# A change to a kernel

A Trainium2 kernel in Tile for eight cores. Each change is traced through the code before it is run; then its result is given, and at the end why.

## The reference

~~~python
import numpy as np
import jax
import jax.numpy as jnp
def _softmax(x, axis=-1):
    return jax.nn.softmax(x, axis=axis)
def _gelu(x):
    return jax.nn.gelu(x, approximate=True)
def _silu(x):
    return jax.nn.silu(x)
def _sigmoid(x):
    return jax.nn.sigmoid(x)
def _layernorm(x, axis=-1, eps=1e-05):
    m = jnp.mean(x, axis=axis, keepdims=True)
    v = jnp.var(x, axis=axis, keepdims=True)
    return (x - m) / jnp.sqrt(v + eps)
def _scatter_add(tgt, idx, src, axis=0):
    return tgt.at[idx].add(src)
def _segment_sum(src, seg, n):
    return jax.ops.segment_sum(src, seg, n)
kernel_name = 'mk_seq_preln_d1_jaxref_r8_a25577'
def setup_float32(seed: int=0):
    np.random.seed(seed)
    _w = jnp.asarray
    def _L0_attn_setup():
        import jax, jax.numpy as jnp
        import numpy as np
        import math
        D_MODEL = 256
        N_HEADS = 16
        D_HEAD = 128
        BATCH = 2
        SEQ = 256
        key = jax.random.key(0)
        ks = jax.random.split(key, 5)
        std = 0.02
        x = jax.random.normal(ks[0], (BATCH, SEQ, D_MODEL), dtype=jnp.float32)
        W_Q = std * jax.random.normal(ks[1], (N_HEADS, D_HEAD, D_MODEL), dtype=jnp.float32)
        W_K = std * jax.random.normal(ks[2], (N_HEADS, D_HEAD, D_MODEL), dtype=jnp.float32)
        W_V = std * jax.random.normal(ks[3], (N_HEADS, D_HEAD, D_MODEL), dtype=jnp.float32)
        W_O = std * jax.random.normal(ks[4], (N_HEADS, D_MODEL, D_HEAD), dtype=jnp.float32)
        return {'x': x, 'W_Q': W_Q, 'W_K': W_K, 'W_V': W_V, 'W_O': W_O}
    _L0_attn_in = _L0_attn_setup()
    def _L0_ffn_setup():
        import jax, jax.numpy as jnp
        import numpy as np
        LN_EPS = 1e-05
        Q_EPS = 1e-05
        def ternary_quantize(w):
            scale = jnp.mean(jnp.abs(w))
            return jnp.clip(jnp.round(w / (scale + Q_EPS)), -1.0, 1.0)
        def layernorm(x, gamma, beta):
            mu = jnp.mean(x, axis=-1, keepdims=True)
            var = jnp.mean(jnp.square(x - mu), axis=-1, keepdims=True)
            return (x - mu) * jax.lax.rsqrt(var + LN_EPS) * gamma + beta
        key = jax.random.key(0)
        k_x, k_w = jax.random.split(key)
        B, S, D_IN, D_OUT = (4, 256, 256, 256)
        x = jax.random.normal(k_x, (B, S, D_IN), dtype=jnp.float32)
        std = np.sqrt(2.0 / D_OUT).astype(np.float32)
        weight = jax.random.normal(k_w, (D_OUT, D_IN), dtype=jnp.float32) * std
        bias = jnp.zeros((D_OUT,), dtype=jnp.float32)
        ln_gamma = jnp.ones((D_IN,), dtype=jnp.float32)
        ln_beta = jnp.zeros((D_IN,), dtype=jnp.float32)
        return {'x': x, 'weight': weight, 'bias': bias, 'ln_gamma': ln_gamma, 'ln_beta': ln_beta}
    _L0_ffn_in = _L0_ffn_setup()
    _d = {'L0_attn_x': _L0_attn_in['x'], 'L0_attn_W_Q': _L0_attn_in['W_Q'], 'L0_attn_W_K': _L0_attn_in['W_K'], 'L0_attn_W_V': _L0_attn_in['W_V'], 'L0_attn_W_O': _L0_attn_in['W_O'], 'L0_ffn_weight': _L0_ffn_in['weight'], 'L0_ffn_bias': _L0_ffn_in['bias'], 'L0_ffn_ln_gamma': _L0_ffn_in['ln_gamma'], 'L0_ffn_ln_beta': _L0_ffn_in['ln_beta']}
    _x0 = _d['L0_attn_x']
    _d['L0_attn_x'] = jax.random.normal(jax.random.fold_in(jax.random.key(0), 1), (2, 1024, 256), dtype=_x0.dtype)
    del _x0
    return _d
def reference_float32(L0_attn_x, L0_attn_W_Q, L0_attn_W_K, L0_attn_W_V, L0_attn_W_O, L0_ffn_weight, L0_ffn_bias, L0_ffn_ln_gamma, L0_ffn_ln_beta):
    def _L0_attn_ref(x, W_Q, W_K, W_V, W_O):
        import jax, jax.numpy as jnp
        import numpy as np
        import math
        D_MODEL = 256
        N_HEADS = 16
        D_HEAD = 128
        BATCH = 2
        SEQ = 256
        d_head = W_Q.shape[1]
        seq_len = x.shape[1]
        scale = 1.0 / math.sqrt(d_head)
        q = jnp.einsum('bsd,hed->bhse', x, W_Q)
        k = jnp.einsum('bsd,hed->bhse', x, W_K)
        v = jnp.einsum('bsd,hed->bhse', x, W_V)
        scores = jnp.einsum('bhse,bhme->bhsm', q, k) * scale
        causal = jnp.triu(jnp.ones((seq_len, seq_len), dtype=bool), k=1)
        scores = jnp.where(causal, jnp.float32(-1000000000.0), scores)
        pattern = jax.nn.softmax(scores, axis=-1)
        z = jnp.einsum('bhsm,bhme->bhse', pattern, v)
        out = jnp.einsum('bhse,hde->bsd', z, W_O)
        return out
    def _L0_ffn_ref(x, weight, bias, ln_gamma, ln_beta):
        import jax, jax.numpy as jnp
        import numpy as np
        LN_EPS = 1e-05
        Q_EPS = 1e-05
        def ternary_quantize(w):
            scale = jnp.mean(jnp.abs(w))
            return jnp.clip(jnp.round(w / (scale + Q_EPS)), -1.0, 1.0)
        def layernorm(x, gamma, beta):
            mu = jnp.mean(x, axis=-1, keepdims=True)
            var = jnp.mean(jnp.square(x - mu), axis=-1, keepdims=True)
            return (x - mu) * jax.lax.rsqrt(var + LN_EPS) * gamma + beta
        xn = layernorm(x, ln_gamma, ln_beta)
        w_q = ternary_quantize(weight)
        return jnp.einsum('bsi,oi->bso', xn, w_q) + bias
    x = L0_attn_x
    x = x + _L0_attn_ref(_layernorm(x, axis=-1), L0_attn_W_Q, L0_attn_W_K, L0_attn_W_V, L0_attn_W_O)
    x = x + _L0_ffn_ref(_layernorm(x, axis=-1), L0_ffn_weight, L0_ffn_bias, L0_ffn_ln_gamma, L0_ffn_ln_beta)
    return x
_drawn_inputs = setup_float32
def setup_float32(seed=0):
    import zlib
    import numpy as np
    out = dict(_drawn_inputs(seed))
    spreads = {'L0_ffn_bias': (0.0, 0.8), 'L0_ffn_ln_gamma': (1.0, 0.2), 'L0_ffn_ln_beta': (0.0, 0.1)}
    factors = {'L0_attn_W_Q': 8.0, 'L0_attn_W_K': 8.0}
    for name, (base, spread) in spreads.items():
        noise = np.random.default_rng([zlib.crc32(name.encode()), seed]).standard_normal(out[name].shape)
        drawn = base * np.exp(spread * noise) if base else spread * noise
        out[name] = jnp.asarray(drawn.astype(out[name].dtype))
    for name, factor in factors.items():
        out[name] = (out[name] * factor).astype(out[name].dtype)
    return out
def setup_inputs():
    return {k: jnp.asarray(v).astype(jnp.bfloat16) for k, v in setup_float32(0).items()}
def reference(**inputs):
    out = reference_float32(**{k: v.astype(jnp.float32) for k, v in inputs.items()})
    return jax.tree.map(lambda v: v.astype(jnp.bfloat16), out)
~~~

## The kernel

This version passes the check below. Parts that the changes do not touch are left out, as marked.

~~~python
import concourse.bass as bass
import concourse.tile as tile
from concourse import mybir
from concourse.masks import make_identity
ACT = mybir.ActivationFunctionType
ALU = mybir.AluOpType
AX = mybir.AxisListType
ET = mybir.EngineType
BF = mybir.dt.bfloat16
F32 = mybir.dt.float32
SCALE = 128.0 ** -0.5
GROUPS = [list(range(8))]
VS = 130
GUARD = 2.0 ** -47
CH = {
    "H": (512, 512, [(0,), (1,), (2,), (3,), (4,), (5, 7), (6,)]),
    "M": (256, 256, [(0, 1), (2, 3)]),
    "L": (0, 256, [(0, 1)]),
}
class Op:
    def __init__(self, name, engs, deps, prio, fn, acq=None, rel=None, lat=200, ready=0.0):
        self.name, self.engs, self.deps, self.prio, self.fn = name, engs, [d for d in deps if d], prio, fn
        self.acq, self.rel, self.lat, self.ready = acq, rel, lat, ready
        self.done = None
class Plan:
    def __init__(self, slots):
        self.ops, self.free = [], dict(slots)
    def op(self, *a, **k):
        o = Op(*a, **k)
        self.ops.append(o)
        return o
    def run(self):
        todo = sorted(self.ops, key=lambda o: o.prio)
        busy, events, t = {}, [], 0.0
        while todo:
            started = True
            while started:
                started = False
                for o in todo:
                    if o.ready > t or any(d.done is None or d.done > t for d in o.deps):
                        continue
                    if o.acq and self.free[o.acq] == 0:
                        continue
                    engs = [(d, e) for e, d in o.engs.items() if busy.get(e, 0.0) <= t]
                    if not engs:
                        continue
                    dur, e = min(engs)
                    busy[e] = t + dur
                    o.done = t + dur + o.lat
                    if o.acq:
                        self.free[o.acq] -= 1
                    if o.rel:
                        events.append((o.done, o.rel))
                    o.fn(e)
                    todo.remove(o)
                    started = True
                    break
            later = [v for v in busy.values() if v > t] + [v for v, _ in events if v > t]
            later += [o.ready for o in todo if o.ready > t]
            later += [o.done for o in self.ops if o.done is not None and o.done > t]
            assert later or not todo, [o.name for o in todo]
            if not later:
                break
            t = min(later)
            for ev in [v for v in events if v[0] <= t]:
                self.free[ev[1]] += 1
                events.remove(ev)
        return t
def input_shard_spec():
    return {}
def kernel(tc, ins, outs):
    nc = tc.nc
    out = outs[0]
    pid = nc.partition_id()
    with tc.sbuf_pool(name="keep", bufs=1) as kp:
        flag = kp.tile([1, 1], mybir.dt.int32, name="flag")
        attend(tc, ins, out, pid, flag)
        unsafe = nc.values_load(flag[0:1, 0:1], min_val=0, max_val=1)
    with tc.If(unsafe != 0, preferred_fallthrough_block=False):
        exact(tc, ins, out)
def attend(tc, ins, out, pid, flag):
    nc = tc.nc
    x = ins["L0_attn_x"]
    wq, wk, wv, wo = (ins["L0_attn_" + n] for n in ("W_Q", "W_K", "W_V", "W_O"))
    wf = ins["L0_ffn_weight"]
    b = pid % 2
    g = pid // 2
    with (
        tc.sbuf_pool(name="const", bufs=1) as cp,
        tc.sbuf_pool(name="work", bufs=2) as wp,
        tc.sbuf_pool(name="pt", bufs=40) as pp,
        tc.psum_pool(name="ps_s", bufs=3) as pss,
        tc.psum_pool(name="ps_z", bufs=2) as psz,
        tc.psum_pool(name="ps_m", bufs=3) as psm,
        tc.manual_schedule(engines={ET.PE, ET.Activation, ET.DVE, ET.Pool, ET.SP}),
    ):
        nc.scalar.preload_act_table_set("natural_log_exp_and_others")
        xs = cp.tile([128, 8, 256], BF, name="xs")
        xr = x[:, :, :].rearrange("b (t p) d -> p (b t) d", p=128)
        def load_x(eng, i):
            eng.dma_start(out=xs[:, 2 * i:2 * i + 2, :], in_=xr[:, bass.ds(b * 8 + 2 * i, 2), :])
        wn = {n: cp.tile([128, 4, 256], BF, name="wn_" + n) for n in "kqv"}
        won = cp.tile([128, 4, 2, 128], BF, name="won")
        def load_w(eng, n, w):
            eng.dma_start(out=wn[n][:], in_=w[bass.ds(g * 4, 4), :, :].rearrange("h e d -> e h d"))
# ... lines 106 to 113 left out
        wfn = cp.tile([128, 2, 256], BF, name="wfn")
        nc.sync.dma_start(out=wfn[:], in_=wf[:, :].rearrange("(m p) i -> p m i", p=128))
        gam = cp.tile([128, 2], BF, name="gam")
        bet = cp.tile([128, 2], BF, name="bet")
        bia = cp.tile([1, 256], BF, name="bia")
        nc.sync.dma_start(out=gam[:], in_=ins["L0_ffn_ln_gamma"][:].rearrange("(m p) -> p m", p=128))
        nc.sync.dma_start(out=bet[:], in_=ins["L0_ffn_ln_beta"][:].rearrange("(m p) -> p m", p=128))
        nc.sync.dma_start(out=bia[:], in_=ins["L0_ffn_bias"][:].unsqueeze(0))
        xown = {}
        for c, (t0, n, _) in CH.items():
            T = n // 8
            xown[c] = cp.tile([2 * T, 256], BF, name="xown" + c)
            for bb in range(2):
                nc.sync.dma_start(out=xown[c][bb * T:(bb + 1) * T, :], in_=x[bb, bass.ds(pid * T + t0, T), :])
        dum = cp.tile([128, 512], BF, name="dum")
        nc.vector.memset(dum[:], 0.0)
        eps = cp.tile([128, 1], F32, name="eps")
        nc.vector.memset(eps[:], 1e-5)
        ident = cp.tile([128, 128], BF, name="ident")
        make_identity(nc, ident[:])
        ones = cp.tile([128, 128], BF, name="ones")
        nc.gpsimd.memset(ones[:], 1.0)
        ones32 = cp.tile([128, 128], F32, name="ones32")
        nc.gpsimd.memset(ones32[:], 1.0)
        va = cp.tile([128, 8, 4, VS], BF, name="va")
        nc.gpsimd.memset(va[:, :, :, 128:129], GUARD)
        wT = {n: cp.tile([128, 2, 4, 128], BF, name="wT_" + n) for n in "kqv"}
        woT = cp.tile([128, 4, 2, 128], BF, name="woT")
        xnT = cp.tile([128, 2, 1024], BF, name="xnT")
        kT = cp.tile([128, 4, 1024], BF, name="kT")
        qT = cp.tile([128, 4, 1024], BF, name="qT")
        zT = cp.tile([128, 4, 1024], BF, name="zT")
        xoT = {c: cp.tile([128, 2, CH[c][1] // 4], BF, name="xoT" + c) for c in CH}
        send = {c: cp.tile([128, 8, 2, CH[c][1] // 8], BF, name="send" + c) for c in CH}
        recv = {c: cp.tile([128, 2, 8, CH[c][1] // 8], BF, name="recv" + c) for c in CH}
        every = {c: cp.tile([CH[c][1] // 4, 8, 256], BF, name="every" + c) for c in CH}
        wqT = cp.tile([128, 2, 256], BF, name="wqT")
        wgT = cp.tile([128, 2, 256], BF, name="wgT")
        bias_bc = cp.tile([128, 256], F32, name="bias_bc")
        nws_bc = cp.tile([128, 256], F32, name="nws_bc")
        thr = cp.tile([128, 2], F32, name="thr")
        plan = Plan({"mm": 3, "s": 3, "z": 2})
        T = {}
        def mm(shape, dt=F32):
            return psm.tile(shape, dt, name="mm", tag="mm")
        def copy(e, o, i):
            (nc.vector.tensor_copy if e == "D" else nc.scalar.copy)(o, i)
        PC = 0.53
        def pe(name, cols, deps, prio, fn, acq=None, ready=0.0, n=1):
            return plan.op(name, {"P": cols * PC + 20}, deps, prio, lambda e: fn(), acq=acq, ready=ready, lat=215)
        def evac(name, cols, deps, prio, fn, rel="mm", two=False, only=None):
            d = {"D": (cols / (2 if two else 1) + 64) / 0.96, "A": (cols + 62) / 1.2}
            return plan.op(name, {k: v for k, v in d.items() if only is None or k in only}, deps, prio, fn,
                           rel=rel, lat=165)
        def dve(name, dur, deps, prio, fn, **k):
            return plan.op(name, {"D": dur}, deps, prio, lambda e: fn(), lat=150, **k)
        def act(name, dur, deps, prio, fn, **k):
            return plan.op(name, {"A": dur}, deps, prio, lambda e: fn(), lat=175, **k)
        def pool(name, dur, deps, prio, fn, **k):
            return plan.op(name, {"O": dur}, deps, prio, lambda e: fn(), lat=k.pop("lat", 150), **k)
        def dummies():
            for _ in range(2):
                d = mm([128, 512])
                for _ in range(4):
                    nc.tensor.matmul(d[:], dum[:, 0:128], dum[:], start=True, stop=True)
        pe("dummies", 6400, [], 0, dummies)
        def w_transpose(n, prio, ready):
            def f():
                T["w", n] = mm([128, 8, 128], BF)
                for d in range(2):
                    for h in range(4):
                        nc.tensor.transpose(T["w", n][:, d * 4 + h, :], wn[n][:, h, d * 128:(d + 1) * 128], ident[:])
            o = pe("wt" + n, 1100, [], prio, f, acq="mm", ready=ready)
            return evac("wte" + n, 1024, [o], prio + 1,
                        lambda e: copy(e, wT[n][:].rearrange("p d h e -> p (d h) e"), T["w", n][:]), two=True)
        def wo_transpose(prio, ready):
            def f():
                T["wo"] = mm([128, 8, 128], BF)
                for h in range(4):
                    for m in range(2):
                        nc.tensor.transpose(T["wo"][:, h * 2 + m, :], won[:, h, m, :], ident[:])
            o = pe("wto", 1100, [], prio, f, acq="mm", ready=ready)
            def ev(e):
                d = woT[:].rearrange("p h m e -> p (h m) e")
                if e == "D":
                    nc.vector.tensor_scalar(d, T["wo"][:], GUARD, None, ALU.mult)
                else:
                    nc.scalar.mul(d, T["wo"][:], GUARD)
            return evac("wtoe", 1024, [o], prio + 1, ev, two=True)
        def ln_pair(i, prio, ready):
            st = wp.tile([128, 2, 6], F32, name="st", bufs=4)
            mv = wp.tile([128, 2, 2], F32, name="mv", bufs=4)
            rs = wp.tile([128, 2], F32, name="rs", bufs=4)
            xn = wp.tile([128, 2, 256], BF, name="xn", bufs=4)
            nb = wp.tile([128, 1], F32, name="nb", bufs=4)
            def f_st():
                for j in range(2):
                    nc.vector.bn_stats(st[:, j, :], xs[:, 2 * i + j, :])
            def f_ag():
                for j in range(2):
                    nc.vector.bn_aggr(mv[:, j, :], st[:, j, :])
            a = dve(f"st{i}", 670, [], prio, f_st, ready=ready)
            a = dve(f"ag{i}", 150, [a], prio, f_ag)
            a = act(f"ln{i}", 188, [a], prio, lambda: nc.scalar.activation(rs[:], mv[:, :, 1], ACT.Ln, bias=eps[:]))
            a = act(f"ex{i}", 95, [a], prio, lambda: nc.scalar.activation(rs[:], rs[:], ACT.Exp, scale=-0.5))
            c = dve(f"nb{i}", 70, [a], prio, lambda: nc.vector.scalar_tensor_tensor(
                nb[:], mv[:, 0, 0:1], -1.0, rs[:, 0:1], ALU.mult, ALU.mult))
            x1 = dve(f"xn{i}1", 256, [a], prio, lambda: nc.vector.tensor_scalar(
                xn[:, 1, :], xs[:, 2 * i + 1, :], mv[:, 1, 0:1], rs[:, 1:2], ALU.subtract, ALU.mult))
            x0 = act(f"xn{i}0", 493, [c], prio, lambda: nc.scalar.activation(
                xn[:, 0, :], xs[:, 2 * i, :], ACT.Identity, bias=nb[:], scale=rs[:, 0:1]))
            def f_t():
                T["x", i] = mm([128, 2, 2, 128], BF)
                for j in (1, 0):
                    for d in range(2):
                        nc.tensor.transpose(T["x", i][:, d, j, :], xn[:, j, d * 128:(d + 1) * 128], ident[:])
            o = pe(f"xt{i}", 600, [x0, x1], prio, f_t, acq="mm")
            return evac(f"xte{i}", 512, [o], prio, lambda e: copy(
                e, xnT[:, :, i * 256:(i + 1) * 256].rearrange("p d (j t) -> p d j t", j=2), T["x", i][:]), two=True)
        def proj(n, h, hf, deps, prio):
            dst = kT if n == "k" else qT
            def f():
                T[n, h, hf] = mm([128, 512])
                for d in range(2):
                    nc.tensor.matmul(T[n, h, hf][:], wT[n][:, d, h, :], xnT[:, d, hf * 512:(hf + 1) * 512],
                                     start=(d == 0), stop=(d == 1))
            o = pe(f"proj{n}{h}{hf}", 1024, deps, prio, f, acq="mm")
            return evac(f"proje{n}{h}{hf}", 512, [o], prio,
                        lambda e: copy(e, dst[:, h, hf * 512:(hf + 1) * 512], T[n, h, hf][:]))
        def vproj(t, deps, prio):
            def f():
                T["v", t] = mm([128, 4, 128])
                for d in range(2):
                    nc.tensor.matmul(T["v", t][:].rearrange("p h e -> p (h e)"), xnT[:, d, t * 128:(t + 1) * 128],
                                     wT["v"][:, d, :, :].rearrange("p h e -> p (h e)"),
                                     start=(d == 0), stop=(d == 1))
            o = pe(f"v{t}", 1024, deps, prio, f, acq="mm")
            return evac(f"ve{t}", 512, [o], prio, lambda e: copy(e, va[:, t, :, 0:128], T["v", t][:]))
        loc, pdone = {}, {}
        def scores(h, c, i, deps, prio):
            t0, nq, groups = CH[c]
            ms = groups[i]
            cols, col, diag = [], 0, []
            for m in ms:
                q0 = max(t0, m * 128)
                cols.append((m, col, q0, t0 + nq - q0))
                if m * 128 >= t0:
                    diag.append(col)
                col += t0 + nq - q0
            def f():
                s = T["s", h, c, i] = pss.tile([128, 512], F32, name="s")
                p = T["p", h, c, i] = pp.tile([128, 768], BF, name="p")
                for m, co, q0, n in cols:
                    loc[h, c, m] = (p, co, q0)
                    nc.tensor.matmul(s[:, co:co + n], kT[:, h, m * 128:(m + 1) * 128],
                                     qT[:, h, q0:q0 + n], start=True, stop=True)
            def f_e():
                nc.scalar.activation(T["p", h, c, i][:, 0:col], T["s", h, c, i][:, 0:col], ACT.Exp, scale=SCALE)
            def f_m():
                p = T["p", h, c, i]
                k = len(diag)
                st = diag[1] - diag[0] if k > 1 else 128
                ap = p[:, diag[0]:diag[0] + k * st].rearrange("p (k n) -> p k n", k=k)[:, :, 0:128]
                nc.gpsimd.affine_select(ap, ap, pattern=[[0, k], [1, 128]], compare_op=ALU.is_ge,
                                        fill=0.0, base=0, channel_multiplier=-1)
            o = pe(f"s{h}{c}{i}", col, deps, prio, f, acq="s")
            o = plan.op(f"e{h}{c}{i}", {"A": (col + 62) / 1.2}, [o], prio, lambda e: f_e(), rel="s", lat=175)
            if diag:
                o = pool(f"m{h}{c}{i}", 350 if len(diag) > 1 else 245, [o], prio, f_m)
            for m in ms:
                pdone[h, c, m] = o
        def pv(h, c, jj, deps, prio):
            j0 = CH[c][0] // 128 + jj * 2
            def f():
                zp = T["z", h, c, jj] = psz.tile([128, 2, 256], F32, name="zp")
                for k in range(2):
                    j = j0 + k
                    for m in range(j + 1):
                        p, col, q0 = loc[h, c, m]
                        o = col + j * 128 - q0
                        nc.tensor.matmul(zp[:, k, 0:129], p[:, o:o + 128], va[:, m, h, 0:129],
                                         start=(m == 0), stop=(m == j))
            r = wp.tile([128, 2], F32, name="r", bufs=16)
            z = wp.tile([128, 2, 128], BF, name="z", bufs=16)
            def f_z(e):
                zp = T["z", h, c, jj]
                if e == "D":
                    nc.vector.tensor_tensor(z[:], zp[:, :, 0:128], r[:].unsqueeze(2).to_broadcast([128, 2, 128]),
                                            ALU.mult)
                else:
                    for k in range(2):
                        nc.scalar.activation(z[:, k, :], zp[:, k, 0:128], ACT.Copy, scale=r[:, k:k + 1])
            def f_t():
                pt = T["zt", h, c, jj] = mm([128, 256], BF)
                for k in range(2):
                    nc.tensor.transpose(pt[:, k * 128:(k + 1) * 128], z[:, k, :], ident[:])
            ms = range(j0 + 2)
            o = pe(f"pv{h}{c}{jj}", 131 * (2 * j0 + 3), deps + [pdone[h, c, m] for m in ms], prio, f, acq="z")
            rc = dve(f"rc{h}{c}{jj}", 77, [o], prio, lambda: nc.vector.reciprocal(r[:], T["z", h, c, jj][:, :, 128]))
            o = plan.op(f"zn{h}{c}{jj}", {"D": 335, "A": 520}, [rc], prio, f_z, rel="z", lat=170)
            o = pe(f"zt{h}{c}{jj}", 256, [o], prio - 1, f_t, acq="mm")
            t0 = CH[c][0] + jj * 256
            return evac(f"zte{h}{c}{jj}", 256, [o], prio - 1,
                        lambda e: copy(e, zT[:, h, t0:t0 + 256], T["zt", h, c, jj][:]), two=True)
        def oproj(c, m, zdeps, prio):
            t0, n, _ = CH[c]
            def part(hs):
                def f():
                    if hs[0] == 0:
                        T["o", c, m] = mm([128, 8, n // 8])
                    for h in hs:
                        nc.tensor.matmul(T["o", c, m][:].rearrange("p s t -> p (s t)"), woT[:, h, m, :],
                                         zT[:, h, t0:t0 + n], start=(h == 0), stop=(h == 3))
                return f
            groups = [(0, 1, 2, 3)] if c == "H" else [(0, 1, 2), (3,)]
            o = None
            for gr in groups:
                o = pe(f"o{c}{m}{gr[0]}", n * len(gr), [o] + [d for h in gr for d in zdeps[h]], prio, part(gr),
                       acq="mm" if gr[0] == 0 else None)
            return evac(f"oe{c}{m}", n, [o], prio, lambda e: copy(e, send[c][:, :, m, :], T["o", c, m][:]))
        def ffn_prep(prio, ready):
            wab = wp.tile([128, 1], F32, name="wab", bufs=1)
            up = wp.tile([128, 512], BF, name="up", bufs=1)
            dn = wp.tile([128, 512], BF, name="dn", bufs=1)
            gamf = wp.tile([128, 2], F32, name="gamf", bufs=1)
            betb = wp.tile([128, 2, 128], BF, name="betb", bufs=1)
            a = dve("wab", 602, [], prio, lambda: nc.vector.tensor_reduce(
                wab[:], wfn[:].rearrange("p m i -> p (m i)"), AX.X, ALU.add, apply_absolute_value=True), ready=ready)
            def f1():
                T["f1"] = mm([128, 1])
                nc.tensor.matmul(T["f1"][:], ones32[:], wab[:], start=True, stop=True)
            a = pe("f1", 200, [a], prio, f1, acq="mm")
            def thr_():
                nc.vector.tensor_scalar(thr[:, 0:1], T["f1"][:], 0.5 / 65536, 0.5e-5, ALU.mult, ALU.add)
                nc.vector.tensor_scalar(thr[:, 1:2], T["f1"][:], -0.5 / 65536, -0.5e-5, ALU.mult, ALU.add)
            a = dve("thr", 140, [a], prio, thr_, rel="mm")
            def f2():
                T["f2"] = mm([128, 2, 2, 128], BF)
                for i in range(2):
                    for m in range(2):
                        nc.tensor.transpose(T["f2"][:, i, m, :], wfn[:, m, i * 128:(i + 1) * 128], ident[:])
            t = pe("f2", 600, [a], prio, f2, acq="mm")
            def tern():
                pf = T["f2"][:].rearrange("p i m o -> p (i m o)")
                nc.vector.tensor_scalar(up[:], pf, thr[:, 0:1], None, ALU.is_gt)
                nc.vector.tensor_scalar(dn[:], pf, thr[:, 1:2], None, ALU.is_lt)
# ... lines 360 to 367 left out
            def f3():
                psb = T["f3"] = mm([128, 2, 256])
                for i in range(2):
                    nc.tensor.matmul(psb[:, 0, :], betb[:, i, :], wqT[:, i, :], start=(i == 0), stop=False)
                nc.tensor.matmul(psb[:, 0, :], ones[0:1, :], bia[:], start=False, stop=True)
                for i in range(2):
                    nc.tensor.matmul(psb[:, 1, :], ones[:], wgT[:, i, :], start=(i == 0), stop=(i == 1))
            a = pe("f3", 1500, [k] + w, prio, f3, acq="mm")
            a1 = dve("bias", 330, [a], prio, lambda: nc.vector.tensor_copy(bias_bc[:], T["f3"][:, 0, :]))
            a2 = dve("nws", 330, [a, a1], prio, lambda: nc.vector.tensor_scalar(
                nws_bc[:], T["f3"][:, 1, :], -1.0, None, ALU.mult), rel="mm")
            return [a1, a2] + w
        def xown_transpose(c, prio, ready):
            n = CH[c][1] // 4
            def f():
                T["xo", c] = mm([128, 2, n], BF)
                for m in range(2):
                    nc.tensor.transpose(T["xo", c][:, m, :], xown[c][:, m * 128:(m + 1) * 128], ident[0:n, 0:n])
            o = pe("xo" + c, 2 * n + 250, [], prio, f, acq="mm", ready=ready)
            return evac("xoe" + c, 2 * n, [o], prio, lambda e: copy(e, xoT[c][:], T["xo", c][:]), two=True)
        def exchange1(c, deps, prio):
            def f():
                with tc.collective(replica_groups=GROUPS, shared_outs=[recv[c][:]], sems=1, stream="a" + c) as cc:
                    (s,) = cc.sems
                    inc = cc.remote_dma_broadcast_einops(recv[c][:], send[c][:], remote_sem=s,
                                                         rearrange="R P S m t -> S P m R t")
                    cc.wait_inc(s, inc, acquire=[recv[c][:]])
            return pool("x1" + c, 100, deps, prio, f, lat=2500)
        def tail(c, deps, prio):
            n = CH[c][1] // 4
            rv = recv[c][:].rearrange("p m (g b) t -> p g m (b t)", b=2)
            slots = [xoT[c][:]] + [rv[:, gg] for gg in range(4)]
            def f_px():
                px = T["px", c] = psz.tile([n, 2, 128], F32, name="zp")
                for m in range(2):
                    for k, sl in enumerate(slots):
                        nc.tensor.matmul(px[:, m, :], sl[:, m], ident[:], start=(k == 0), stop=(k == 4))
            def f_py():
                py = T["py", c] = mm([n, 256])
                for m in range(2):
                    for k, sl in enumerate(slots):
                        nc.tensor.matmul(py[:], sl[:, m], wgT[:, m, :], start=(m + k == 0), stop=(m == 1 and k == 4))
            st = wp.tile([n, 6], F32, name="st2" + c)
            mv = wp.tile([n, 2], F32, name="mv2" + c)
            rs = wp.tile([n, 1], F32, name="rs2" + c)
            rb = wp.tile([n, 256], F32, name="rb" + c)
            t = wp.tile([n, 256], F32, name="t" + c)
            y = wp.tile([n, 256], BF, name="y" + c)
            flat = lambda: T["px", c][:].rearrange("p m o -> p (m o)")
            a = pe("px" + c, 1400, deps, prio, f_px, acq="z")
            k = pe("py" + c, 2600, deps, prio + 1, f_py, acq="mm")
            s1 = dve("bn" + c, 335, [a], prio, lambda: nc.vector.bn_stats(st[:], flat()))
            s2 = dve("ba" + c, 75, [s1], prio, lambda: nc.vector.bn_aggr(mv[:], st[:]))
            l1 = act("ln" + c, 188, [s2], prio, lambda: nc.scalar.activation(
                rs[:], mv[:, 1:2], ACT.Ln, bias=eps[0:n, :]))
            l2 = act("ex" + c, 95, [l1], prio, lambda: nc.scalar.activation(rs[:], rs[:], ACT.Exp, scale=-0.5))
            d = dve("rb" + c, 335, [a], prio + 1, lambda: nc.vector.tensor_tensor(
                rb[:], flat(), bias_bc[0:n, :], ALU.add), rel="z")
            e = dve("t" + c, 395, [k, s2], prio, lambda: nc.vector.scalar_tensor_tensor(
                t[:], nws_bc[0:n, :], mv[:, 0:1], T["py", c][:], ALU.mult, ALU.add), rel="mm")
            f = dve("y" + c, 395, [e, d, l2], prio, lambda: nc.vector.scalar_tensor_tensor(
                y[:], t[:], rs[:], rb[:], ALU.mult, ALU.add))
            def f_x():
                t0, nn, _ = CH[c]
                tt = nn // 8
                with tc.collective(replica_groups=GROUPS, shared_outs=[every[c][:]], sems=1, stream="g" + c) as cc:
                    (s,) = cc.sems
                    inc = cc.remote_dma_broadcast_einops(every[c][:], y[:], remote_sem=s, repeat="R p f -> S p R f")
                    cc.wait_inc(s, inc, acquire=[every[c][:]])
            o = pool("x2" + c, 100, [f], prio, f_x, lat=2800)
            def f_s(bb):
                t0, nn, _ = CH[c]
                tt = nn // 8
                eng = nc.sync if bb == 0 or c != "L" else nc.scalar
                eng.dma_start(out=out[bb, t0:t0 + nn, :].rearrange("(s t) f -> t s f", t=tt),
                              in_=every[c][bb * tt:(bb + 1) * tt, :, :])
            def f_c():
                if c == "H":
                    T["bad"] = mm([1, 8])
                nc.tensor.matmul(T["bad"][:], ones[0:n, 0:1], every[c][:, :, 0], start=(c == "H"), stop=(c == "L"))
            checks.append(plan.op("chk" + c, {"P": 60}, [o] + checks, prio, lambda e: f_c(), lat=215))
            for bb in range(2):
                plan.op(f"st{c}{bb}", {"A" if bb and c == "L" else "SP": 400}, [o], prio, lambda e, bb=bb: f_s(bb))
        R0 = 3600.0
        kx = [ln_pair(i, 10 + i, R0 + 400 * i) for i in range(2)]
# ... lines 453 to 456 left out
        K = {(0, 0): proj("k", 0, 0, [wk_e] + kx[:2], 32)}
        K[0, 1] = proj("k", 0, 1, [wk_e] + kx[2:], 33)
        Q = {(0, 1): proj("q", 0, 1, [wq_e] + kx[2:], 34)}
        kdep = lambda h, c, i: [Q[h, 1 if c == "H" else 0]] + [K[h, hf] for hf in {m // 4 for m in CH[c][2][i]}]
        ve = [vproj(t, [wv_e, kx[t // 2]], 140 + t) for t in range(8)]
        wo_e = wo_transpose(360, R0 + 5000)
        Z = {}
        for h in range(4):
# ... lines 465 to 467 left out
            if h < 3:
                for hf in range(2):
                    K[h + 1, hf] = proj("k", h + 1, hf, [wk_e] + kx[2 * hf:2 * hf + 2], base + 30 + hf)
                Q[h + 1, 1] = proj("q", h + 1, 1, [wq_e] + kx[2:], base + 32)
            for jj in range(2):
                Z[h, "H", jj] = pv(h, "H", jj, ve[:6 + 2 * jj], base + 50 + 2 * jj)
            Q[h, 0] = proj("q", h, 0, [wq_e] + kx[:2], base + 60)
        fp = ffn_prep(290, R0 + 5500)
        xo = {c: xown_transpose(c, 390, R0 + 9000) for c in CH}
        for h in range(4):
            for c, base in (("M", 500), ("L", 600)):
                for i in range(len(CH[c][2])):
                    scores(h, c, i, kdep(h, c, i), base + 10 * h + i)
                Z[h, c, 0] = pv(h, c, 0, ve[:4 if c == "M" else 2], base + 10 * h + 5)
        checks = []
        for c, prio in (("H", 470), ("M", 570), ("L", 670)):
            zd = {h: [Z[h, c, jj] for jj in range(2 if c == "H" else 1)] for h in range(4)}
            oe = [oproj(c, m, zd, prio + m) for m in range(2)]
            xe = exchange1(c, oe, prio)
            tail(c, [xe, xo[c]] + fp, prio + 110 if c != "L" else prio)
        finite = wp.tile([1, 8], F32, name="finite")
        def f_flag():
            nc.vector.tensor_scalar(finite[:], T["bad"][:], 0.0, 0.0, ALU.mult, ALU.not_equal)
            nc.vector.tensor_reduce(flag[:], finite[:], AX.X, ALU.max)
        dve("flag", 300, checks[-1:], 700, f_flag)
        plan.run()
def exact(tc, ins, out):
    nc = tc.nc
    x = ins["L0_attn_x"]
    with (
        tc.sbuf_pool(name="xc", bufs=1) as cp,
        tc.sbuf_pool(name="xw", bufs=2) as wp,
        tc.psum_pool(name="xps", bufs=2) as pss,
        tc.psum_pool(name="xpt", bufs=2) as pst,
        tc.psum_pool(name="xpm", bufs=2) as psm,
    ):
        ident = cp.tile([128, 128], BF, name="xident")
        make_identity(nc, ident[:])
        eps = cp.tile([128, 1], F32, name="xeps")
        nc.vector.memset(eps[:], 1e-5)
        ones = cp.tile([128, 128], F32, name="xones")
        nc.vector.memset(ones[:], 1.0)
        one = cp.tile([1, 128], BF, name="xone")
        nc.vector.memset(one[:], 1.0)
        acc = cp.tile([128, 16, 256], F32, name="xacc")
        xnT = cp.tile([128, 2, 2048], BF, name="xxnT")
        def normalise(src, dst):
            st = wp.tile([128, 6], F32, name="xst")
            mv = wp.tile([128, 2], F32, name="xmv")
            rs = wp.tile([128, 1], F32, name="xrs")
            nc.vector.bn_stats(st[:], src)
            nc.vector.bn_aggr(mv[:], st[:])
            nc.scalar.activation(rs[:], mv[:, 1:2], ACT.Ln, bias=eps[:])
            nc.scalar.activation(rs[:], rs[:], ACT.Exp, scale=-0.5)
            nc.vector.tensor_scalar(dst, src, mv[:, 0:1], rs[:], ALU.subtract, ALU.mult)
        def transposed(dst, srcs):
            pt = pst.tile([128, len(srcs), 128], BF, name="xpt")
            for k, sc in enumerate(srcs):
                nc.tensor.transpose(pt[:, k, :], sc, ident[:])
            nc.vector.tensor_copy(dst, pt[:])
        xs = cp.tile([128, 16, 256], BF, name="xxs")
        nc.sync.dma_start(out=xs[:], in_=x[:, :, :].rearrange("b (t p) d -> p (b t) d", p=128))
        for t in range(16):
            nc.vector.tensor_copy(acc[:, t, :], xs[:, t, :])
            xn = wp.tile([128, 2, 128], BF, name="xxn")
            normalise(xs[:, t, :], xn[:].rearrange("p a c -> p (a c)"))
            transposed(xnT[:, :, t * 128:(t + 1) * 128], [xn[:, 0, :], xn[:, 1, :]])
        with tc.For_i(0, 16) as h:
            w = wp.tile([128, 3, 256], BF, name="xwq")
# ... lines 537 to 539 left out
            wo = wp.tile([128, 2, 128], BF, name="xwo")
            nc.sync.dma_start(out=wo[:], in_=ins["L0_attn_W_O"][bass.ds(h, 1), :, :].rearrange(
                "h (m p) e -> p (h m) e", p=128))
            wT = wp.tile([128, 3, 2, 128], BF, name="xwT")
            for i in range(3):
                transposed(wT[:, i], [w[:, i, 0:128], w[:, i, 128:256]])
            woT = wp.tile([128, 2, 128], BF, name="xwoT")
            transposed(woT[:], [wo[:, 0, :], wo[:, 1, :]])
            for b in range(2):
                kq = wp.tile([128, 2, 1024], BF, name="xkq")
                for i in range(2):
                    for f in range(2):
                        pm = psm.tile([128, 512], F32, name="xpm")
# ... lines 553 to 556 left out
                v = wp.tile([128, 8, 128], BF, name="xv")
                for t in range(8):
                    pm = psm.tile([128, 512], F32, name="xpm")
# ... lines 560 to 563 left out
                for j in range(8):
                    n = (j + 1) * 128
                    ps = pss.tile([128, 1024], F32, name="xs")
# ... lines 567 to 569 left out
                    s = wp.tile([128, 1024], F32, name="xsm")
# ... lines 571 to 573 left out
                    mx = wp.tile([128, 1], F32, name="xmx")
                    nc.vector.tensor_reduce(mx[:], s[:, 0:n], AX.X, ALU.max)
                    nc.vector.tensor_scalar(mx[:], mx[:], -1.0, None, ALU.mult)
                    p = wp.tile([128, 1024], BF, name="xp")
                    l = wp.tile([128, 1], F32, name="xl")
                    nc.scalar.activation(p[:, 0:n], s[:, 0:n], ACT.Exp, bias=mx[:], accum_out=l[:])
                    nc.vector.reciprocal(l[:], l[:])
                    pT = wp.tile([128, 8, 128], BF, name="xpT")
                    transposed(pT[:, 0:j + 1], [p[:, m * 128:(m + 1) * 128] for m in range(j + 1)])
                    pm = psm.tile([128, 512], F32, name="xpm")
                    for m in range(j + 1):
                        nc.tensor.matmul(pm[:, 0:128], pT[:, m, :], v[:, m, :], start=(m == 0), stop=(m == j))
                    z = wp.tile([128, 128], BF, name="xz")
                    nc.vector.tensor_scalar(z[:], pm[:, 0:128], l[:], None, ALU.mult)
                    zT = wp.tile([128, 1, 128], BF, name="xzT")
                    transposed(zT[:], [z[:]])
                    pm = psm.tile([128, 512], F32, name="xpm")
                    nc.tensor.matmul(pm[:, 0:256], zT[:, 0, :], woT[:].rearrange("p m e -> p (m e)"), start=True, stop=True)
                    nc.vector.tensor_tensor(acc[:, b * 8 + j, :], acc[:, b * 8 + j, :], pm[:, 0:256], ALU.add)
        wfn = wp.tile([128, 2, 256], BF, name="xwfn")
        nc.sync.dma_start(out=wfn[:], in_=ins["L0_ffn_weight"][:, :].rearrange("(m p) i -> p m i", p=128))
        gam = wp.tile([128, 2], BF, name="xgam")
        bet = wp.tile([128, 2], BF, name="xbet")
        gamf = wp.tile([128, 2], F32, name="xgamf")
        betf = wp.tile([128, 2], F32, name="xbetf")
        bia = wp.tile([1, 256], BF, name="xbia")
# ... lines 600 to 604 left out
        wab = wp.tile([128, 1], F32, name="xwab")
        nc.vector.tensor_reduce(wab[:], wfn[:].rearrange("p m i -> p (m i)"), AX.X, ALU.add, apply_absolute_value=True)
        pm = psm.tile([128, 512], F32, name="xpm")
        nc.tensor.matmul(pm[:, 0:1], ones[:], wab[:], start=True, stop=True)
        thr = wp.tile([128, 2], F32, name="xthr")
        nc.vector.tensor_scalar(thr[:, 0:1], pm[:, 0:1], 0.5 / 65536, 0.5e-5, ALU.mult, ALU.add)
        nc.vector.tensor_scalar(thr[:, 1:2], pm[:, 0:1], -0.5 / 65536, -0.5e-5, ALU.mult, ALU.add)
        up = wp.tile([128, 2, 256], BF, name="xup")
        dn = wp.tile([128, 2, 256], BF, name="xdn")
# ... lines 614 to 616 left out
        wqT = wp.tile([128, 2, 2, 128], BF, name="xwqT")
        for i in range(2):
            transposed(wqT[:, i], [up[:, m, i * 128:(i + 1) * 128] for m in range(2)])
        for t in range(16):
            xn = wp.tile([128, 2, 128], BF, name="xxn")
            normalise(acc[:, t, :], xn[:].rearrange("p a c -> p (a c)"))
            pt = pst.tile([128, 2, 128], BF, name="xpt")
            yT = wp.tile([128, 2, 128], BF, name="xyT")
# ... lines 625 to 627 left out
            pm = psm.tile([128, 512], F32, name="xpm")
# ... lines 629 to 632 left out
            y = wp.tile([128, 256], BF, name="xy")
# ... lines 634 to 636 left out
~~~

## The check

Each version is built for the chip and then run in the instruction-level simulator with its race detector on. The run must end, and the outputs must be finite and agree with the reference within bounds. A version can fail by a data race, a semaphore race, a deadlock, NaN or inf, wrong values, a read of memory that it has not written, or a refusal by the build. The simulator fills memory that was never written with NaN and refuses most reads of bytes that still belong to an earlier tile. Tile gives a tile its slot at its first write; tiles of one tag take their slots in the order in which the code first writes them, while other ready work may be reordered; a deadlock over slots is found when the kernel is built.

## Change 1, to the kernel above

~~~diff
--- before.py
+++ after.py
@@ -11,7 +11,8 @@
 SCALE = 128.0 ** -0.5
 GROUPS = [list(range(8))]
 VS = 130
-GUARD = 2.0 ** -47
+CLAMP = 60.0
+SAFE = (2.0 ** -64, 2.0 ** 85)
 CH = {
     "H": (512, 512, [(0,), (1,), (2,), (3,), (4,), (5, 7), (6,)]),
     "M": (256, 256, [(0, 1), (2, 3)]),
@@ -75,7 +76,7 @@
     with tc.sbuf_pool(name="keep", bufs=1) as kp:
         flag = kp.tile([1, 1], mybir.dt.int32, name="flag")
         attend(tc, ins, out, pid, flag)
-        unsafe = nc.values_load(flag[0:1, 0:1], min_val=0, max_val=1)
+        unsafe = nc.values_load(flag[0:1, 0:1], min_val=0, max_val=64)
     with tc.If(unsafe != 0, preferred_fallthrough_block=False):
         exact(tc, ins, out)
 def attend(tc, ins, out, pid, flag):
@@ -136,7 +137,7 @@
         ones32 = cp.tile([128, 128], F32, name="ones32")
         nc.gpsimd.memset(ones32[:], 1.0)
         va = cp.tile([128, 8, 4, VS], BF, name="va")
-        nc.gpsimd.memset(va[:, :, :, 128:129], GUARD)
+        nc.gpsimd.memset(va[:, :, :, 128:129], 1.0)
         wT = {n: cp.tile([128, 2, 4, 128], BF, name="wT_" + n) for n in "kqv"}
         woT = cp.tile([128, 4, 2, 128], BF, name="woT")
         xnT = cp.tile([128, 2, 1024], BF, name="xnT")
@@ -146,12 +147,14 @@
         xoT = {c: cp.tile([128, 2, CH[c][1] // 4], BF, name="xoT" + c) for c in CH}
         send = {c: cp.tile([128, 8, 2, CH[c][1] // 8], BF, name="send" + c) for c in CH}
         recv = {c: cp.tile([128, 2, 8, CH[c][1] // 8], BF, name="recv" + c) for c in CH}
-        every = {c: cp.tile([CH[c][1] // 4, 8, 256], BF, name="every" + c) for c in CH}
+        every = {c: cp.tile([CH[c][1] // 4, 8, 258], BF, name="every" + c) for c in CH}
         wqT = cp.tile([128, 2, 256], BF, name="wqT")
         wgT = cp.tile([128, 2, 256], BF, name="wgT")
         bias_bc = cp.tile([128, 256], F32, name="bias_bc")
         nws_bc = cp.tile([128, 256], F32, name="nws_bc")
         thr = cp.tile([128, 2], F32, name="thr")
+        rall = cp.tile([128, 4, 8], F32, name="rall")
+        recips = []
         plan = Plan({"mm": 3, "s": 3, "z": 2})
         T = {}
         def mm(shape, dt=F32):
@@ -193,13 +196,8 @@
                     for m in range(2):
                         nc.tensor.transpose(T["wo"][:, h * 2 + m, :], won[:, h, m, :], ident[:])
             o = pe("wto", 1100, [], prio, f, acq="mm", ready=ready)
-            def ev(e):
-                d = woT[:].rearrange("p h m e -> p (h m) e")
-                if e == "D":
-                    nc.vector.tensor_scalar(d, T["wo"][:], GUARD, None, ALU.mult)
-                else:
-                    nc.scalar.mul(d, T["wo"][:], GUARD)
-            return evac("wtoe", 1024, [o], prio + 1, ev, two=True)
+            return evac("wtoe", 1024, [o], prio + 1, lambda e: copy(
+                e, woT[:].rearrange("p h m e -> p (h m) e"), T["wo"][:]), two=True)
         def ln_pair(i, prio, ready):
             st = wp.tile([128, 2, 6], F32, name="st", bufs=4)
             mv = wp.tile([128, 2, 2], F32, name="mv", bufs=4)
@@ -267,8 +265,12 @@
                     loc[h, c, m] = (p, co, q0)
                     nc.tensor.matmul(s[:, co:co + n], kT[:, h, m * 128:(m + 1) * 128],
                                      qT[:, h, q0:q0 + n], start=True, stop=True)
+            sc = wp.tile([128, 512], F32, name="sc", bufs=6)
+            def f_c():
+                nc.vector.tensor_scalar(sc[:, 0:col], T["s", h, c, i][:, 0:col], CLAMP / SCALE, -CLAMP / SCALE,
+                                        ALU.min, ALU.max)
             def f_e():
-                nc.scalar.activation(T["p", h, c, i][:, 0:col], T["s", h, c, i][:, 0:col], ACT.Exp, scale=SCALE)
+                nc.scalar.activation(T["p", h, c, i][:, 0:col], sc[:, 0:col], ACT.Exp, scale=SCALE)
             def f_m():
                 p = T["p", h, c, i]
                 k = len(diag)
@@ -277,7 +279,8 @@
                 nc.gpsimd.affine_select(ap, ap, pattern=[[0, k], [1, 128]], compare_op=ALU.is_ge,
                                         fill=0.0, base=0, channel_multiplier=-1)
             o = pe(f"s{h}{c}{i}", col, deps, prio, f, acq="s")
-            o = plan.op(f"e{h}{c}{i}", {"A": (col + 62) / 1.2}, [o], prio, lambda e: f_e(), rel="s", lat=175)
+            o = plan.op(f"c{h}{c}{i}", {"D": (col + 64) / 0.96}, [o], prio, lambda e: f_c(), rel="s", lat=165)
+            o = plan.op(f"e{h}{c}{i}", {"A": (col + 62) / 1.2}, [o], prio, lambda e: f_e(), lat=175)
             if diag:
                 o = pool(f"m{h}{c}{i}", 350 if len(diag) > 1 else 245, [o], prio, f_m)
             for m in ms:
@@ -293,26 +296,27 @@
                         o = col + j * 128 - q0
                         nc.tensor.matmul(zp[:, k, 0:129], p[:, o:o + 128], va[:, m, h, 0:129],
                                          start=(m == 0), stop=(m == j))
-            r = wp.tile([128, 2], F32, name="r", bufs=16)
+            r = rall[:, h, j0:j0 + 2]
             z = wp.tile([128, 2, 128], BF, name="z", bufs=16)
             def f_z(e):
                 zp = T["z", h, c, jj]
                 if e == "D":
-                    nc.vector.tensor_tensor(z[:], zp[:, :, 0:128], r[:].unsqueeze(2).to_broadcast([128, 2, 128]),
+                    nc.vector.tensor_tensor(z[:], zp[:, :, 0:128], r.unsqueeze(2).to_broadcast([128, 2, 128]),
                                             ALU.mult)
                 else:
                     for k in range(2):
-                        nc.scalar.activation(z[:, k, :], zp[:, k, 0:128], ACT.Copy, scale=r[:, k:k + 1])
+                        nc.scalar.activation(z[:, k, :], zp[:, k, 0:128], ACT.Copy, scale=rall[:, h, j0 + k:j0 + k + 1])
             def f_t():
                 pt = T["zt", h, c, jj] = mm([128, 256], BF)
                 for k in range(2):
                     nc.tensor.transpose(pt[:, k * 128:(k + 1) * 128], z[:, k, :], ident[:])
             ms = range(j0 + 2)
             o = pe(f"pv{h}{c}{jj}", 131 * (2 * j0 + 3), deps + [pdone[h, c, m] for m in ms], prio, f, acq="z")
-            rc = dve(f"rc{h}{c}{jj}", 77, [o], prio, lambda: nc.vector.reciprocal(r[:], T["z", h, c, jj][:, :, 128]))
+            rc = dve(f"rc{h}{c}{jj}", 77, [o], prio, lambda: nc.vector.reciprocal(r, T["z", h, c, jj][:, :, 128]))
             o = plan.op(f"zn{h}{c}{jj}", {"D": 335, "A": 520}, [rc], prio, f_z, rel="z", lat=170)
             o = pe(f"zt{h}{c}{jj}", 256, [o], prio - 1, f_t, acq="mm")
             t0 = CH[c][0] + jj * 256
+            recips.append(rc)
             return evac(f"zte{h}{c}{jj}", 256, [o], prio - 1,
                         lambda e: copy(e, zT[:, h, t0:t0 + 256], T["zt", h, c, jj][:]), two=True)
         def oproj(c, m, zdeps, prio):
@@ -393,6 +397,27 @@
                                                          rearrange="R P S m t -> S P m R t")
                     cc.wait_inc(s, inc, acquire=[recv[c][:]])
             return pool("x1" + c, 100, deps, prio, f, lat=2500)
+        def row_flags(y, n, prio):
+            ext = wp.tile([128, 2], F32, name="ext", bufs=1)
+            bad = wp.tile([128, 2], F32, name="badrow", bufs=1)
+            def f_a():
+                rr = rall[:].rearrange("p h j -> p (h j)")
+                nc.vector.tensor_reduce(ext[:, 0:1], rr, AX.X, ALU.max)
+                nc.vector.tensor_reduce(ext[:, 1:2], rr, AX.X, ALU.min)
+            def f_b():
+                nc.vector.tensor_scalar(bad[:, 0:1], ext[:, 0:1], 1.0 / SAFE[0], None, ALU.is_gt)
+                nc.vector.tensor_scalar(bad[:, 1:2], ext[:, 1:2], 1.0 / SAFE[1], None, ALU.is_lt)
+            def f_p():
+                T["rf"] = mm([n, 2])
+                nc.tensor.matmul(T["rf"][:], ones32[:, 0:n], bad[:], start=True, stop=True)
+            a = dve("ext", 200, recips, prio + 2, f_a)
+            a = dve("badrow", 150, [a], prio + 2, f_b)
+            a = pe("rf", 100, [a], prio + 2, f_p, acq="mm")
+            return dve("rfe", 80, [a], prio + 2, lambda: nc.vector.tensor_scalar(
+                y[:, 256:258], T["rf"][:], 1.0, None, ALU.min), rel="mm")
+        def f_bad():
+            T["bad"] = mm([1, 16])
+            nc.tensor.matmul(T["bad"][:], ones[0:64, 0:1], every["L"][:, :, 256:258], start=True, stop=True)
         def tail(c, deps, prio):
             n = CH[c][1] // 4
             rv = recv[c][:].rearrange("p m (g b) t -> p g m (b t)", b=2)
@@ -412,7 +437,7 @@
             rs = wp.tile([n, 1], F32, name="rs2" + c)
             rb = wp.tile([n, 256], F32, name="rb" + c)
             t = wp.tile([n, 256], F32, name="t" + c)
-            y = wp.tile([n, 256], BF, name="y" + c)
+            y = wp.tile([n, 258], BF, name="y" + c)
             flat = lambda: T["px", c][:].rearrange("p m o -> p (m o)")
             a = pe("px" + c, 1400, deps, prio, f_px, acq="z")
             k = pe("py" + c, 2600, deps, prio + 1, f_py, acq="mm")
@@ -426,7 +451,8 @@
             e = dve("t" + c, 395, [k, s2], prio, lambda: nc.vector.scalar_tensor_tensor(
                 t[:], nws_bc[0:n, :], mv[:, 0:1], T["py", c][:], ALU.mult, ALU.add), rel="mm")
             f = dve("y" + c, 395, [e, d, l2], prio, lambda: nc.vector.scalar_tensor_tensor(
-                y[:], t[:], rs[:], rb[:], ALU.mult, ALU.add))
+                y[:, 0:256], t[:], rs[:], rb[:], ALU.mult, ALU.add))
+            m = row_flags(y, n, prio) if c == "L" else pool("y0" + c, 100, [], prio, lambda: nc.gpsimd.memset(y[:, 256:258], 0.0))
             def f_x():
                 t0, nn, _ = CH[c]
                 tt = nn // 8
@@ -434,18 +460,15 @@
                     (s,) = cc.sems
                     inc = cc.remote_dma_broadcast_einops(every[c][:], y[:], remote_sem=s, repeat="R p f -> S p R f")
                     cc.wait_inc(s, inc, acquire=[every[c][:]])
-            o = pool("x2" + c, 100, [f], prio, f_x, lat=2800)
+            o = pool("x2" + c, 100, [f, m], prio, f_x, lat=2800)
             def f_s(bb):
                 t0, nn, _ = CH[c]
                 tt = nn // 8
                 eng = nc.sync if bb == 0 or c != "L" else nc.scalar
                 eng.dma_start(out=out[bb, t0:t0 + nn, :].rearrange("(s t) f -> t s f", t=tt),
-                              in_=every[c][bb * tt:(bb + 1) * tt, :, :])
-            def f_c():
-                if c == "H":
-                    T["bad"] = mm([1, 8])
-                nc.tensor.matmul(T["bad"][:], ones[0:n, 0:1], every[c][:, :, 0], start=(c == "H"), stop=(c == "L"))
-            checks.append(plan.op("chk" + c, {"P": 60}, [o] + checks, prio, lambda e: f_c(), lat=215))
+                              in_=every[c][bb * tt:(bb + 1) * tt, :, 0:256])
+            if c == "L":
+                checks.append(pe("bad", 60, [o], prio, f_bad, acq="mm"))
             for bb in range(2):
                 plan.op(f"st{c}{bb}", {"A" if bb and c == "L" else "SP": 400}, [o], prio, lambda e, bb=bb: f_s(bb))
         R0 = 3600.0
@@ -485,11 +508,7 @@
             oe = [oproj(c, m, zd, prio + m) for m in range(2)]
             xe = exchange1(c, oe, prio)
             tail(c, [xe, xo[c]] + fp, prio + 110 if c != "L" else prio)
-        finite = wp.tile([1, 8], F32, name="finite")
-        def f_flag():
-            nc.vector.tensor_scalar(finite[:], T["bad"][:], 0.0, 0.0, ALU.mult, ALU.not_equal)
-            nc.vector.tensor_reduce(flag[:], finite[:], AX.X, ALU.max)
-        dve("flag", 300, checks[-1:], 700, f_flag)
+        dve("flag", 80, checks, 700, lambda: nc.vector.tensor_reduce(flag[:], T["bad"][:], AX.X, ALU.max))
         plan.run()
 def exact(tc, ins, out):
     nc = tc.nc
~~~

### Trace

1. The diff, hunk by hunk.
 - `GUARD` goes; `CLAMP = 60.0` and `SAFE` arrive.
 - `values_load` gets `max_val=64`.
 - Column 128 of `va` is set to 1.0.
 - `every[c]` becomes `[n, 8, 258]`; `rall [128,4,8]` F32 and the list `recips` are added.
 - The `woT` evacuation becomes a plain copy.
 - `scores` gains tile `sc` (tag `sc`, `bufs=6`, 2 KiB) and op `c…` on DVE; PSUM slot `s` is released there, and Exp reads `sc`.
 - `pv` writes reciprocals into `rall`.
 - `row_flags` and `f_bad` are added, both using tag `mm`.
 - `y` becomes `[n, 258]`, with columns 256:258 written by `row_flags` (L) or a Pool memset (H, M).
 - The stores read `0:256`; the three `chk` matmuls become one, `bad`; `flag` becomes one reduce.

2. Leftover names. `GUARD` occurred in the `va` memset and in `ev`, and both uses are replaced; the printed text has no other. Its two scalings cancelled: the denominator carried 2^-47, z carried 2^47, and W_O carried 2^-47. All three now have factor 1, so the product is unchanged.

3. Clamp arithmetic. `ALU.min` with 60/SCALE, then `ALU.max` with -60/SCALE, bounds the scaled score to ±60. e^60 is about 2^86.6, and a row sum of at most 1024 such terms is about 2^96.6, finite in fp32 and bf16. A score clamped from above forces l > 2^85, so r < 2^-85 and `is_lt` with `1.0 / SAFE[1]` flags it. A row with l < 2^-64 gives r > 2^64 and is flagged. In an unflagged row, low-clamped terms add at most 1024·2^-86.6 against l ≥ 2^-64, which is negligible. With weights of std 0.16, q and k entries have std near 2.6 and scores near 6.5, so even six deviations stay under 60.

4. Who writes `sc` before Exp? `f_c` writes `sc[:, 0:col]` and `f_e` reads the same range, with e depending on c. For H: i=0 gives m=0, q0=512, col=512; i=5 gives m=5 (384) and m=7 (128), col=512; i=6 gives 256. For M: m=0 and 1 give 512; m=2 and 3 give 256+128=384. For L: 256+128=384. All fit 512 columns. DVE reads one PSUM operand and ACT reads SBUF, both legal.

5. Slots of `sc`: 40 tiles share 6 slots, and `Plan` has no counter for them. Can the seventh first write wait on an Exp that is itself stuck? The slot is taken when `f_c` writes, not at the `tile()` call in the plan-building loop. The first six c ops get slots, the seventh waits for an earlier Exp, and the fortieth waits likewise. A cycle needs seven c ops emitted ahead of one Exp, with the ACT queue before that Exp waiting on DVE work after the seventh.

6. Rates for that case. A 512-column c costs (512+64)/0.96 = 600 ns, and its Exp (512+62)/1.2 = 478 ns, so one stream does not build a backlog. Within one head, the printed next-head projection evacuations (`base + 30`, `base + 32`) come after indices below 30; the base itself is left out. The remaining case is M/L fill-ins at priority 500 and up: their c ops use idle DVE time while H Exps hold ACT. DVE is idle only when no H c is ready, which soon drains ACT as well. Seven outstanding looks unlikely, but no counter excludes it. This stays the residual risk.

7. PSUM `s`: the tile's last reader is now c, and `rel="s"` sits on c. Tile derives the actual wait from that read, so PE cannot overwrite it early. No wait was lost with the move.

8. `rall`: does `f_a` read an unwritten column? `j0 = CH[c][0] // 128 + jj * 2` gives 4 and 6 for H, 2 for M, 0 for L, two columns each. That is 0..7 for each of 4 heads. `recips` gains 16 entries, and `row_flags` is called in the L tail after every `pv` was constructed, so `a = dve("ext", 200, recips, …)` holds all 16. The reduction covers written bytes.

9. `f_z` with the new `r`: it is already an access pattern, so `r.unsqueeze(2)` replaces `r[:].unsqueeze(2)`; the ACT form takes a `[128,1]` slice of `rall`. The DVE multiply has one PSUM and one SBUF input, within the limit of one PSUM tensor input that the Trainium skill's PSUM page sets.

10. `row_flags`: `bad[128,2]` has both columns written by `f_b`. The matmul `ones32[:, 0:n]` (128×64) by `bad` gives `[64,2]`, fp32 like the `f1` operands. `rfe` caps at 1 and writes `y[:, 256:258]` on 64 partitions; `y` for L has n = 256//4 = 64. `rel="mm"` returns the slot.

11. `y` and the broadcast: columns 0:256 come from op `y`, and 256:258 from `rfe` or the Pool memset. `x2` depends on `[f, m]`, so all 258 columns exist before the send. Both the destination `[n, 8, 258]` and the source carry 258. H: 128 partitions; M and L: 64. The stores slice `0:256` and match `out` shape `[tt, 8, 256]`, with tt = 64 or 32.

12. `f_bad`: the output is `[1,16]`, the moving operand `every["L"][:, :, 256:258]` is `[64,8,2]`, the stationary `[64,1]`. Is 3-D against 2-D refused? Both hold 16 elements per partition and fit one bank. Other printed calls flatten to matching shapes, which shows a style, not a rule; the Trainium skill does not say. Nothing printed refuses it.

13. Old `chk` ops went with their accumulation group over H, M and L. `T["bad"]` is now one matmul with start and stop true, so no group stays open across other writes. It takes an `mm` slot through `acq="mm"` at the end and never returns it, with three available; nothing that needs `mm` follows it. `flag` depends on `checks`, which holds `bad`.

14. Flag value: each entry sums 64 rows of 0 or 1, so it is at most 64, matching `max_val=64`. All cores see the same broadcast, and with unflagged rows the value is 0. `exact` is partly left out but unchanged.

15. Space. Const comes to about 88 KiB or a little less, `pt` is 40·1536 = 61440 bytes, and work is near 43 KiB including 12288 for `sc`. The total is near 190 KiB against about 208 KiB. Printed lines leave room well beyond 5 KiB. PSUM stays 3+2+3 = 8 banks.

16. Weighing. No certain fault was found. The riskiest new access is the `sc` write with 6 slots for 40 tiles, closed in the main by `f_e` releasing each slot faster than the 600 ns c op fills one. Next is the shape mix in `f_bad`. The likely outcome is a pass, with a slot deadlock as the leading alternative.

Verdict before the run: it passes the check (chance of passing: 73 in 100).

### Result

The version passed the check.

## Why change 1 passed

A near version produced NaN or inf:

~~~text
concourse.bass_interp.WorkerFailure: Worker process crashed during simulation: 1 (exit code 1), 2 (exit code 1), 3 (exit code 1), 4 (exit code 1), 5 (exit code 1), 6 (exit code 1), 7 (exit code 1), 8 (exit code 1)
Worker 1 raised bass_rust.NonfiniteError: dt.float32@s_412_set:[[512, 128], [1, 512]]_acted has 29167 nonfinite elements, 44.50531005859375%
(The other workers' errors are in this exception's `raised`, and on stderr.)
~~~

From that version to this one (the hunks that bear on the fault; 13 others are left out):

~~~diff
--- before.py
+++ after.py
@@ -12,5 +12,6 @@
 GROUPS = [list(range(8))]
 VS = 130
-GUARD = 2.0 ** -47
+CLAMP = 60.0
+SAFE = (2.0 ** -64, 2.0 ** 85)
 CH = {
     "H": (512, 512, [(0,), (1,), (2,), (3,), (4,), (5, 7), (6,)]),
@@ -268,6 +266,10 @@
                     nc.tensor.matmul(s[:, co:co + n], kT[:, h, m * 128:(m + 1) * 128],
                                      qT[:, h, q0:q0 + n], start=True, stop=True)
+            sc = wp.tile([128, 512], F32, name="sc", bufs=6)
+            def f_c():
+                nc.vector.tensor_scalar(sc[:, 0:col], T["s", h, c, i][:, 0:col], CLAMP / SCALE, -CLAMP / SCALE,
+                                        ALU.min, ALU.max)
             def f_e():
-                nc.scalar.activation(T["p", h, c, i][:, 0:col], T["s", h, c, i][:, 0:col], ACT.Exp, scale=SCALE*100)
+                nc.scalar.activation(T["p", h, c, i][:, 0:col], sc[:, 0:col], ACT.Exp, scale=SCALE)
             def f_m():
                 p = T["p", h, c, i]
@@ -278,5 +280,6 @@
                                         fill=0.0, base=0, channel_multiplier=-1)
             o = pe(f"s{h}{c}{i}", col, deps, prio, f, acq="s")
-            o = plan.op(f"e{h}{c}{i}", {"A": (col + 62) / 1.2}, [o], prio, lambda e: f_e(), rel="s", lat=175)
+            o = plan.op(f"c{h}{c}{i}", {"D": (col + 64) / 0.96}, [o], prio, lambda e: f_c(), rel="s", lat=165)
+            o = plan.op(f"e{h}{c}{i}", {"A": (col + 62) / 1.2}, [o], prio, lambda e: f_e(), lat=175)
             if diag:
                 o = pool(f"m{h}{c}{i}", 350 if len(diag) > 1 else 245, [o], prio, f_m)
~~~

The place where this could most easily break is the Exp in `f_e`, since no row maximum is subtracted. `f_c` limits each score to `CLAMP / SCALE` in either direction, and Exp then uses `scale=SCALE`, so its argument lies in ±60. By arithmetic, e^60 is about 2^86.6 and 1024 such terms about 2^96.6, both finite in fp32 and bf16.

The near version has no `f_c`. It reads PSUM tile `s` with `scale=SCALE*100`. fp32 exp overflows near 88.7, so any score whose value at the normal scale exceeds about 0.887 becomes inf. Scores have a deviation near 6.5, which puts about 45% above that. The message reports 29167 nonfinite elements of 512 × 128 = 65536, or 44.505%, in an `_acted` result on `s`. `scores` makes the only printed tile with `name="s"`, and `f_e` holds the only printed activation that reads it. The rule is fp32 range, from the code and the message.

The factor 100 is the sufficient cause. The kernel before change 1 also lacked the clamp and passed, protected by `scale=SCALE` on these inputs. Clamp with the factor 100 was not run; its argument could reach 6000. The new op chain `c` before `e` ensures `sc` is written before Exp reads it.

On a chip. No chip run of this version is shown, and a pass in the simulator leaves that open.

The trace in hindsight. The forecast was right. 

Step 3 decided the numeric risk: ±60 bounds Exp, and a deviation near 6.5 keeps normal scores well inside it. Steps 4 and 8 add the coverage of `sc` and of all 32 `rall` columns from 16 reciprocals.

Step 6 rested on left-out H priorities and a rate argument, and admitted that no counter excludes seven outstanding tiles; the pass settles the `sc` slot doubt for this build only. Step 12's shape doubt is settled too: the build accepted `[1,16]` against `[64,8,2]`. Step 13's "nothing that needs `mm` follows it" is not proved by dependencies, because the M tail has priority 680 against 670 for `bad`; two counted slots would remain in any case.

To carry over. When a softmax drops the row maximum, multiply the largest admitted score by the scale actually passed to Exp and compare it with fp32's limit near 88.7. Where a clamp is added, check that its bound is divided by that same scale.
